# A change to a kernel

A Trainium2 kernel in raw Bass. Each change is traced through the code before it is run; then its result is given, and at the end why.

## The inputs

From the reference program:

~~~python
kernel_name = 'mk_macaron_d1_jaxref_r4_767e16'
_drawn_inputs = setup_inputs
def setup_inputs(seed: int=0):
    np.random.seed(seed)
    _w = jnp.asarray
    def _L0_attn_setup():
        import jax, jax.numpy as jnp
        import numpy as np
        EMBED = 256
        HEADS = 16
        key = jax.random.key(seed)
        ks = jax.random.split(key, 6)
        N, S = (1, 1024)
        half = EMBED // 2
        x = jax.random.normal(ks[0], (N, S, EMBED), dtype=jnp.float32)
        Wq = jax.random.normal(ks[1], (half, half), dtype=jnp.float32) * 0.02
        Wk = jax.random.normal(ks[2], (half, half), dtype=jnp.float32) * 0.02
        Wv = jax.random.normal(ks[3], (half, half), dtype=jnp.float32) * 0.02
        Wo = jax.random.normal(ks[4], (EMBED, half), dtype=jnp.float32) * 0.02
        bo = jnp.zeros((EMBED,), dtype=jnp.float32)
        return {'x': x, 'Wq': Wq, 'Wk': Wk, 'Wv': Wv, 'Wo': Wo, 'bo': bo}
    _L0_attn_in = _L0_attn_setup()
    def _L0_ffn_setup():
        import jax, jax.numpy as jnp
        import numpy as np
        B, N, D = (4, 512, 256)
        SPARSITY = 0.01
        key = jax.random.key(seed)
        k1, k2, k3 = jax.random.split(key, 3)
        x = jax.random.normal(k1, (B, N, D), dtype=jnp.float32)
        spatial = jax.random.normal(k2, (D, D), dtype=jnp.float32) * 0.02
        freq = jnp.fft.fft(spatial, axis=-1)
        k = int(D * SPARSITY)
        mag = jnp.abs(freq)
        kth = jax.lax.top_k(mag, k)[0][:, -1:]
        w_sparse = jnp.where(mag >= kth, freq, 0.0 + 0j)
        bias = jax.random.normal(k3, (D,), dtype=jnp.float32) * 0.01
        return {'x': x, 'w_freq_real': jnp.real(w_sparse).astype(jnp.float32), 'w_freq_imag': jnp.imag(w_sparse).astype(jnp.float32), 'bias': bias}
    _L0_ffn_in = _L0_ffn_setup()
    _d = {'L0_attn_x': _L0_attn_in['x'], 'L0_attn_Wq': _L0_attn_in['Wq'], 'L0_attn_Wk': _L0_attn_in['Wk'], 'L0_attn_Wv': _L0_attn_in['Wv'], 'L0_attn_Wo': _L0_attn_in['Wo'], 'L0_attn_bo': _L0_attn_in['bo'], 'L0_ffn_w_freq_real': _L0_ffn_in['w_freq_real'], 'L0_ffn_w_freq_imag': _L0_ffn_in['w_freq_imag'], 'L0_ffn_bias': _L0_ffn_in['bias']}
    _x0 = _d['L0_attn_x']
    _d['L0_attn_x'] = jax.random.normal(jax.random.fold_in(jax.random.key(seed), 1), (8, 512, 256), dtype=_x0.dtype)
    del _x0
    return _d
def setup_inputs(seed=0):
    import zlib
    import numpy as np
    out = dict(_drawn_inputs(seed))
    spreads = {'L0_attn_bo': (0.0, 0.1)}
    factors = {'L0_attn_Wq': 8.0,
     'L0_attn_Wk': 8.0,
     'L0_attn_Wv': 8.0,
     'L0_attn_Wo': 8.0,
     'L0_ffn_bias': 6.884}
    for name, (base, spread) in spreads.items():
        noise = np.random.default_rng([zlib.crc32(name.encode()), seed]).standard_normal(out[name].shape)
        drawn = base * np.exp(spread * noise) if base else spread * noise
        out[name] = jnp.asarray(drawn.astype(out[name].dtype))
    for name, factor in factors.items():
        out[name] = (out[name] * factor).astype(out[name].dtype)
    return out
~~~

## The kernel

This version passes the check below. Parts that the changes do not touch are left out, as marked.

~~~python
import concourse.bass as bass
from concourse import mybir
from contextlib import ExitStack
F32 = mybir.dt.float32
BF16 = mybir.dt.bfloat16
I32 = mybir.dt.int32
ALU = mybir.AluOpType
ACT = mybir.ActivationFunctionType
AX = mybir.AxisListType
B, S, E = 8, 512, 256
H, Dh = 16, 8
HD = H * Dh
P = 128
T = S // P
C = E // P
PARTS = 3
TERMS = PARTS * PARTS
SROW = TERMS * Dh
ROWS = SROW + PARTS
EPS = 1e-5
SCORE_SCALE = 1.0 / float(E // H) ** 0.5
SAFE_SCORE = 60.0
SAFE_PRODUCT = (SAFE_SCORE / SCORE_SCALE) ** 2 / 1.05
NORM_POWER = -0.5
QUADS = 16
PAIRS = 2 * QUADS
# ... lines 27 to 34 stand in the diff
PRE_NAMES = [n for v in PREFIX.values() for n in v]
PROLOGUE, EPILOGUE = -1, B
def static(v):
    return isinstance(v, int)
def ring_base(it):
    if static(it) and it <= 0:
        return 0 if it == PROLOGUE else NPRE
    if static(it) and it == EPILOGUE:
        return ring_base(B - 1) + NSUF
    return it * (NPRE + NSUF) + (NPRE - NSUF)
def jobs_of(it):
    pre = not (static(it) and it >= B - 1)
    suf = not (static(it) and it <= 0)
    return [(s, name) for s in range(QUADS)
            for name in (SUFFIX.get(s, []) if suf else []) + (PREFIX.get(s, []) if pre else [])]
def evac_count(name, it):
    return ring_base(it) + [n for _, n in jobs_of(it)].index(name) + 1
def quad_units(s):
    g, par, kt = s // 8, (s % 8) // 4, s % 4
    return g, par, kt, [8 * g + 2 * j + par for j in range(4)]
def build_macaron(nc, x, wq_t, wk_t, wv_t, wo_rows, w_re, w_im, bias, cos_tab, sin_tab, ident_in,
# ... lines 56 to 63 stand in the diff
            return ctx.enter_context(nc.sbuf_tensor(name, shape, dt))
        def sem(name):
            return ctx.enter_context(nc.semaphore(name))
        ident = sb("ident", [P, P])
        head_ones = sb("head_ones", [P, 32], BF16)
        cos_sb = sb("cos_sb", [P, C, E])
        sin_sb = sb("sin_sb", [P, C, E])
        nsin_sb = sb("nsin_sb", [P, C, E])
        wre_sb = sb("wre_sb", [P, C, E])
        wim_sb = sb("wim_sb", [P, C, E])
        are_t = sb("are_t", [P, C, E])
        aim_t = sb("aim_t", [P, C, E])
        half_ffn = sb("half_ffn", [P, C, E])
        wq_sb = sb("wq_sb", [P, HD])
        wk_sb = sb("wk_sb", [P, HD])
        wv_sb = sb("wv_sb", [P, HD])
        wo_sb = sb("wo_sb", [P, 2, E])
        bias_raw = sb("bias_raw", [P, E])
        half_bias = sb("half_bias", [P, E])
        power = sb("power", [P, T])
        x_in = [sb(f"x_in{i}", [P, T, E]) for i in range(2)]
        x1 = [sb(f"x1_{i}", [P, T, E]) for i in range(2)]
        x2 = sb("x2", [P, T, E])
        x_out = sb("x_out", [P, T, E])
        xh = sb("xh", [P, T, E])
        lh = sb("lh", [P, T, HD])
        stats = [sb(f"stats{i}", [P, T, 6]) for i in range(3)]
# ... lines 91 to 97 stand in the diff
        rest = sb("rest", [P, S])
        sq_q = sb("sq_q", [P, S], BF16)
        sq_k = sb("sq_k", [P, S], BF16)
        QS = [sb(f"QS{i}", [P, H, S], BF16) for i in range(2)]
        KS = [sb(f"KS{i}", [P, H, S], BF16) for i in range(2)]
        VS = [sb(f"VS{i}", [P, T, H, COL]) for i in range(2)]
        probs = [sb(f"probs{i}", [P, 2, S]) for i in range(PRING)]
        ot_t = sb("ot_t", [P, S // 32, 32])
        recip = sb("recip", [P, S // 32, 2])
        on = sb("on", [P, S // 32, 32])
        otn = [sb(f"otn{g}", [P, S]) for g in range(2)]
        norms = sb("norms", [64, 1])
        norm_row = sb("norm_row", [1, 64])
        norm_prod = sb("norm_prod", [1, H])
        worst = sb("worst", [1, 1])
        safe = sb("safe", [1, 1], I32)
        neg_max = sb("neg_max", [P, T, H])
        shift = sb("shift", [H, PARTS, S], BF16)
        shift_rest = sb("shift_rest", [H, S])
        ones_row = sb("ones_row", [H, S], BF16)
# ... lines 118 to 124 stand in the diff
        ks_ones = sem("ks_ones")
        consts_set = sem("consts_set")
        bias_set = sem("bias_set")
        nsin_set = sem("nsin_set")
        ffn_mm = sem("ffn_mm")
        ffn_copied = sem("ffn_copied")
        misc_ready = sem("misc_ready")
        evacuated = sem("evacuated")
        stats_done = [sem(f"stats_done{i}") for i in range(3)]
        mv_done = [sem(f"mv_done{i}") for i in range(3)]
        veps_done = [sem(f"veps_done{i}") for i in range(3)]
        rstd_done = [sem(f"rstd_done{i}") for i in range(3)]
        normed = [sem(f"normed{i}") for i in range(3)]
        xb_done = sem("xb_done")
        x2b_done = sem("x2b_done")
# ... lines 140 to 149 stand in the diff
        max_used = sem("max_used")
        maxT_ready = sem("maxT_ready")
        shift_step = sem("shift_step")
        shift_ready = sem("shift_ready")
        shift_loaded = sem("shift_loaded")
# ... lines 155 to 160 left out
        out_stored = sem("out_stored")
        block = ctx.enter_context(nc.Block())
        def wait(eng, s, value):
            if static(value) and value <= 0:
                return
            eng.wait_ge(s, value)
        def wait_alone(eng, s, value):
            if not static(value):
                value = eng.to_reg(value)
                eng.wait_ge(ones_set, 1)
            wait(eng, s, value)
        def iterations(eng, body):
            body(0, 0)
            with eng.Fori(1, B - 1, 2) as i:
                body(i, 1)
                body(i + 1, 0)
            body(B - 1, 1)
        def is_first(it):
            return static(it) and it == 0
        def is_last(it):
            return static(it) and it == B - 1
        @block.sync
        def _(sp):
# ... lines 184 to 220 stand in the diff
                    sp.dma_start(KS[i][SROW + j:SROW + j + 1, :, :], ones_row[:, :]).then_inc(ks_ones, 16)
            stack_parts(0, 0, PROLOGUE)
            shift_rows(0, 0)
            def body(it, par):
                if not (static(it) and it + 2 >= B):
                    wait_alone(sp, evacuated, ring_base(it))
# ... lines 227 to 236 stand in the diff
                body(i + 1, 0)
# ... lines 238 to 244 stand in the diff
            nc.gpsimd.memset(power[:, :], NORM_POWER).then_inc(consts_set, 1)
            for i in range(2):
                nc.gpsimd.memset(VS[i][:, :, :, :], 0.0).then_inc(consts_set, 1)
            pool.wait_ge(consts_set, 3)
            for i in range(2):
                for par in range(2):
                    nc.gpsimd.memset(VS[i][:, :, par::2, DEN + Dh * par:DEN + Dh * (par + 1)], 1.0).then_inc(consts_set, 1)
# ... lines 252 to 259 stand in the diff
                wait(pool, veps_done[k], b + 1)
                nc.gpsimd.tensor_tensor(rstd[k][:, :], veps[k][:, :], power[:, :], ALU.pow).then_inc(rstd_done[k], 1)
            def add_bias(buf, done):
                nc.gpsimd.tensor_tensor(buf[:, :, :], buf[:, :, :],
                                        half_bias[:, :].unsqueeze(1).to_broadcast([P, T, E]), ALU.add).then_inc(done, 1)
            def norm0(b, par):
                rstd_of(0, b)
                wait(pool, normed[0], b + 1)
                add_bias(x_in[par], xb_done)
            def prefix(b):
                rstd_of(1, b)
                for parts, sq, step in ((qp, sq_q, qp_step), (kp, sq_k, kp_step)):
                    wait(pool, step, 3 * b + 1)
                    nc.gpsimd.tensor_tensor(sq[:, :], parts[:, 0, :], parts[:, 0, :], ALU.mult).then_inc(sq_done, 1)
            def suffix_norm(b):
# ... lines 275 to 282 stand in the diff
                if not is_first(it):
                    suffix_norm(it - 1)
                if not is_last(it):
                    prefix(it + 1)
                if tail:
                    norm0(it + 2, par)
            body(0, 0)
            with pool.Fori(1, B - 3, 2) as i:
                body(i, 1)
                body(i + 1, 0)
            for it in range(B - 3, B):
                body(it, it % 2, tail=it + 2 < B)
# ... lines 295 to 308 stand in the diff
            act.wait_ge(ffn_mm, 2)
            nc.scalar.copy(aim_t[:, :, :], scores[0][:, 1, :].rearrange("p (c e) -> p c e", c=C)).then_inc(ffn_copied, 1)
            act.wait_ge(ffn_mm, 3)
            nc.scalar.mul(half_ffn[:, :, :], scores[1][:, 0, :].rearrange("p (c e) -> p c e", c=C),
                          0.5 / E).then_inc(ffn_copied, 1)
            def body(b, par):
                for u in range(PAIRS):
                    wait(act, scores_ready, PAIRS * b + u + 1)
                    wait(act, quad_done, QUADS * b + (u - PRING) // 2 + 1)
                    nc.scalar.activation(probs[u % PRING][:, :, :], scores[u % 2][:, :, :], ACT.Exp,
                                         scale=SCORE_SCALE).then_inc(exp_done, 1)
            iterations(act, body)
# ... lines 321 to 375 stand in the diff
                        last = nc.tensor.transpose(bank[:, t * P:(t + 1) * P], lh[:, t, :], ident[:, :])
                elif name in ("QT", "KT"):
                    after("LT")
                    last = mm(bank[:, :], (wq_sb if name == "QT" else wk_sb)[:, :], leftT[:, :], start=True, stop=True)
                elif name == "V":
                    for t in range(T):
                        last = mm(bank[:, t * HD:(t + 1) * HD], leftT[:, t * P:(t + 1) * P], wv_sb[:, :],
                                  start=True, stop=True)
                elif name == "N":
                    wait_alone(pe, sq_done, 2 * (b + 1))
                    mm(bank[0:32, :], head_ones[:, :], sq_q[:, :], start=True, stop=True)
                    last = mm(bank[32:64, :], head_ones[:, :], sq_k[:, :], start=True, stop=True)
                elif name == "NT":
                    after("N")
# ... lines 390 to 406 stand in the diff
                    wait(pe, evacuated, ring_base(b))
                if s % 8 == 0:
                    wait(pe, ot_taken, 2 * b + g - 1)
                wait(pe, exp_done, PAIRS * b + 2 * s + 2)
                for j, h in enumerate(heads):
                    last = mm(ot[g][COL * j:COL * (j + 1), :], VS[par][:, kt, h, :],
                              probs[(2 * s + j // 2) % PRING][:, j % 2, :], start=s % 8 == 0, stop=s % 8 == 7)
                last.then_inc(quad_done, 1)
            def maxima(b, par, base):
                wait_alone(pe, guard_step, 3 * (b + 1))
# ... lines 417 to 424 stand in the diff
                            if n >= 2:
                                wait(pe, max_used, H * T * b + n - 1)
                            mm(misc[n % 2][:, :], QS[par][0:SROW, h, t * P:(t + 1) * P], KS[par][0:SROW, h, :],
                               start=True, stop=True).then_inc(max_ready, 1)
                    wait(pe, max_used, H * T * (b + 1))
                    for t in range(T):
                        last = mm(misc[0][0:H, t * P:(t + 1) * P], neg_max[:, t, :], ident[:, :], start=True, stop=True)
                    last.then_inc(maxT_ready, 1)
                    wait(pe, shift_step, 3 * b + 2)
                with pe.Else():
                    pe.sem_inc(max_ready, H * T)
                    pe.sem_inc(maxT_ready, 1)
            def run_jobs(it, s):
                for n, (at, name) in enumerate(jobs_of(it)):
# ... lines 439 to 449 stand in the diff
            def body(it, par):
                for s in range(QUADS):
                    for u in (2 * s + 2, 2 * s + 3):
# ... lines 453 to 459 stand in the diff
                    run_jobs(it, s)
                    if s == GUARD_SLOT and not is_last(it):
                        maxima(it + 1, 1 - par, ring_base(it) + len(jobs_of(it)))
            iterations(pe, body)
            for s in range(QUADS):
                run_jobs(EPILOGUE, s)
        @block.vector
# ... lines 467 to 476 stand in the diff
                last.then_inc(mv_done[k], 1)
            def norm_apply(k, src, dst, width, b):
                wait(dve, rstd_done[k], b + 1)
                for t in range(T):
                    last = nc.vector.tensor_scalar(dst[:, t, 0:width], src[:, t, 0:width], mv[k][:, t, 0:1],
                                                   rstd[k][:, t:t + 1], ALU.subtract, ALU.mult)
# ... lines 483 to 492 stand in the diff
                wait(dve, step, 3 * b + 2)
                nc.vector.tensor_copy(parts[:, 1, :], rest[:, :]).then_inc(step, 1)
                wait(dve, step, 3 * b + 3)
                return nc.vector.tensor_tensor(parts[:, 2, :], rest[:, :], parts[:, 1, :], ALU.subtract)
# ... lines 497 to 527 stand in the diff
                    for r in range(2):
                        last = nc.vector.tensor_copy(
                            VS[par][:, :, r::2, Dh * r:Dh * (r + 1)],
                            bank[:, :].rearrange("p (t h r d) -> p t h r d", t=T, r=2, d=Dh)[:, :, :, r, :])
                    last.then_inc(evacuated, 1)
                elif name == "N":
                    nc.vector.reduce_max(norms[:, :], bank[0:64, :], AX.X).then_inc(evacuated, 1)
                elif name == "NT":
                    nc.vector.tensor_copy(norm_row[:, :], bank[0:1, 0:64]).then_inc(evacuated, 1)
                    wait(dve, evacuated, base + n + 1)
                    nc.vector.tensor_tensor(norm_prod[:, :], norm_row[:, 0:H], norm_row[:, 32:32 + H], ALU.mult).then_inc(guard_step, 1)
# ... lines 539 to 542 left out
            def normalize(b, g):
                wait(dve, quad_done, QUADS * b + 8 * (g + 1))
                nc.vector.transpose(ot_t[:, :, :].rearrange("p c r -> p (c r)"), ot[g][:, :]).then_inc(ot_taken, 1)
                wait(dve, ot_taken, 2 * b + g + 1)
                nc.vector.reciprocal(recip[:, :, :], ot_t[:, :, DEN::Dh]).then_inc(ot_step, 1)
                wait(dve, ot_step, 4 * b + 2 * g + 1)
                nc.vector.tensor_tensor(on[:, :, 0:DEN].rearrange("p c (r d) -> p c r d", d=Dh),
                                        ot_t[:, :, 0:DEN].rearrange("p c (r d) -> p c r d", d=Dh),
                                        recip[:, :, :].unsqueeze(3).to_broadcast([P, S // 32, 2, Dh]),
                                        ALU.mult).then_inc(ot_step, 1)
                wait(dve, ot_step, 4 * b + 2 * g + 2)
                nc.vector.transpose(otn[g][:, :], on[:, :, :].rearrange("p c r -> p (c r)")).then_inc(otn_ready, 1)
            def guard(b):
                wait_alone(dve, guard_step, 3 * (b + 1))
                wait_alone(dve, shift_loaded, 48 * b)
                small = dve.value_load(safe[0:1, 0:1], min_val=0, max_val=1)
                with dve.If(small == 0):
                    for n in range(H * T):
                        wait(dve, max_ready, H * T * b + n + 1)
                        nc.vector.tensor_reduce(neg_max[:, n % T, n // T:n // T + 1], misc[n % 2][:, :], AX.X, ALU.max,
                                                negate=True).then_inc(max_used, 1)
                    wait(dve, maxT_ready, b + 1)
                    bank = misc[0][0:H, :]
                    nc.vector.tensor_copy(shift[:, 0, :], bank).then_inc(shift_step, 1)
                    wait(dve, shift_step, 3 * b + 1)
                    nc.vector.tensor_tensor(shift_rest[:, :], bank, shift[:, 0, :], ALU.subtract).then_inc(shift_step, 1)
                    wait(dve, shift_step, 3 * b + 2)
                    nc.vector.tensor_copy(shift[:, 1, :], shift_rest[:, :]).then_inc(shift_step, 1)
                    wait(dve, shift_step, 3 * b + 3)
                    nc.vector.tensor_tensor(shift[:, 2, :], shift_rest[:, :], shift[:, 1, :], ALU.subtract).then_inc(shift_ready, 1)
# ... lines 573 to 599 stand in the diff
                        normalize(it - 1, 1)
                    if s == 8:
                        normalize(it, 0)
                    run_jobs(it, par, s)
                    if s == GUARD_SLOT - 1 and tail:
                        norm0(it + 2, par)
                    if s == GUARD_SLOT and not is_last(it):
                        guard(it + 1)
            body(0, 0)
            with dve.Fori(1, B - 3, 2) as i:
                body(i, 1)
                body(i + 1, 0)
            for it in range(B - 3, B):
                body(it, it % 2, tail=it + 2 < B)
            normalize(B - 1, 1)
            for s in range(QUADS):
                run_jobs(EPILOGUE, 0, s)
def kernel(L0_attn_x, L0_attn_Wq, L0_attn_Wk, L0_attn_Wv, L0_attn_Wo, L0_attn_bo,
           L0_ffn_w_freq_real, L0_ffn_w_freq_imag, L0_ffn_bias):
    import numpy as np
    import concourse.bacc as bacc
    from concourse.bass_utils import run_bass_kernel_spmd
    wo_rows = np.zeros((2, P, E), np.float32)
    wo = np.asarray(L0_attn_Wo)
    for h in range(H):
        g, j, par = h // 8, (h % 8) // 2, h % 2
        r = COL * j + Dh * par
        wo_rows[g, r:r + Dh, :] = wo[:, h * Dh:(h + 1) * Dh].T
    wo_rows[0, DEN, :] = np.asarray(L0_attn_bo)
    angle = 2.0 * np.pi * (np.outer(np.arange(E), np.arange(E)) % E) / E
    head_ones = np.zeros((P, 32), np.float32)
    head_ones[np.arange(P), np.arange(P) // Dh] = 1.0
    import ml_dtypes
    arrays = {
        "x": np.ascontiguousarray(L0_attn_x),
        "wq_t": np.ascontiguousarray(np.asarray(L0_attn_Wq).T),
        "wk_t": np.ascontiguousarray(np.asarray(L0_attn_Wk).T),
        "wv_t": np.ascontiguousarray(np.asarray(L0_attn_Wv).T),
        "wo_rows": wo_rows,
        "w_re": np.ascontiguousarray(L0_ffn_w_freq_real),
        "w_im": np.ascontiguousarray(L0_ffn_w_freq_imag),
# ... lines 641 to 653 left out
~~~

## The check

Each version is built for the chip and then run in the instruction-level simulator with its race detector on. The run must end, and the outputs must be finite and agree with the reference within bounds. A version can fail by a data race, a semaphore race, a deadlock, NaN or inf, wrong values, a read of memory that it has not written, or a refusal by the build. The simulator fills memory that was never written with NaN and refuses most reads of bytes that still belong to an earlier tile.

## Change 1, to the kernel above

~~~diff
--- before.py
+++ after.py
@@ -27,8 +27,10 @@
 PRING = 4
 COL = 32
 DEN = 16
-PREFIX = {0: ["T1a", "T1b"], 2: ["F1a", "F1b"], 5: ["LT"], 6: ["QT", "KT"], 7: ["V"], 9: ["N"], 10: ["NT"]}
-SUFFIX = {1: ["WOa", "WOb"], 4: ["T3a", "T3b"], 7: ["F2a"], 8: ["F2b"]}
+PREFIX = {0: ["T1_0", "T1_1"], 1: ["F1_0", "F1_1"], 2: ["F1_2", "F1_3"], 4: ["LT"], 5: ["QT"], 6: ["KT"],
+          8: ["V"], 10: ["N"], 11: ["NT"]}
+SUFFIX = {3: ["WO_0"], 4: ["WO_1"], 5: ["WO_2"], 6: ["WO_3"], 9: ["T3_0"], 10: ["T3_1"],
+          11: ["F2_0"], 12: ["F2_1"], 13: ["F2_2"], 14: ["F2_3"]}
 GUARD_SLOT = 12
 NPRE = sum(len(v) for v in PREFIX.values())
 NSUF = sum(len(v) for v in SUFFIX.values())
@@ -56,8 +58,8 @@
                   head_ones_in, out):
     x_v = x.rearrange("b (p t) e -> b p (t e)", t=T)
     out_v = out.rearrange("b (p t) e -> b p (t e)", t=T)
-    q_scr = nc.dram_tensor("q_scr", [H, PARTS * Dh, S], BF16, kind="Internal").ap()
-    k_scr = nc.dram_tensor("k_scr", [H, TERMS * Dh, S], BF16, kind="Internal").ap()
+    q_scr = nc.dram_tensor("q_scr", [HD, PARTS, S], BF16, kind="Internal").ap()
+    k_scr = nc.dram_tensor("k_scr", [HD, PARTS, PARTS, S], BF16, kind="Internal").ap()
     ctx = ExitStack()
     with ctx:
         def sb(name, shape, dt=F32):
@@ -91,7 +93,7 @@
         mv = [sb(f"mv{i}", [P, T, 2]) for i in range(3)]
         veps = [sb(f"veps{i}", [P, T]) for i in range(3)]
         rstd = [sb(f"rstd{i}", [P, T]) for i in range(3)]
-        xT = sb("xT", [P, C, S])
+        xT = sb("xT", [P, T, C, P])
         leftT = sb("leftT", [P, S])
         qp = sb("qp", [P, PARTS, S], BF16)
         kp = sb("kp", [P, PARTS, S], BF16)
@@ -118,7 +120,9 @@
         scores = [ctx.enter_context(nc.psum_tensor(f"scores{i}", [P, 2, S], F32)) for i in range(2)]
         ot = [ctx.enter_context(nc.psum_tensor(f"ot{i}", [P, S], F32)) for i in range(2)]
         misc = [ctx.enter_context(nc.psum_tensor(f"misc{i}", [P, S], F32)) for i in range(2)]
-        spec_loaded = sem("spec_loaded")
+        re_loaded = sem("re_loaded")
+        im_loaded = sem("im_loaded")
+        ident_loaded = sem("ident_loaded")
         small_loaded = sem("small_loaded")
         x_loaded = [sem(f"x_loaded{i}") for i in range(2)]
         ones_set = sem("ones_set")
@@ -140,10 +144,8 @@
         qp_step = sem("qp_step")
         kp_step = sem("kp_step")
         sq_done = sem("sq_done")
-        q_stored = sem("q_stored")
-        k_stored = sem("k_stored")
-        qs_loaded = sem("qs_loaded")
-        ks_loaded = sem("ks_loaded")
+        parts_stored = [sem(f"parts_stored{g}") for g in range(2)]
+        rows_loaded = [sem(f"rows_loaded{g}") for g in range(2)]
         guard_step = sem("guard_step")
         shift_zero = sem("shift_zero")
         max_ready = sem("max_ready")
@@ -184,37 +186,43 @@
             def load_x(b, par):
                 sp.dma_start(x_in[par][:, :, :].rearrange("p t e -> p (t e)"), x_v[b]).then_inc(x_loaded[par], 16)
             def stack_parts(b, par, it):
-                wait_alone(sp, evacuated, evac_count("QT", it))
-                wait_alone(sp, qs_loaded, 48 * b)
-                for i in range(PARTS):
-                    sp.dma_start(q_scr[:, i * Dh:(i + 1) * Dh, :], qp[:, i, :]).then_inc(q_stored, 16)
-                wait_alone(sp, evacuated, evac_count("KT", it))
-                wait_alone(sp, ks_loaded, 16 * b)
-                for j in range(PARTS):
-                    for i in range(PARTS):
-                        r = (PARTS * j + i) * Dh
-                        sp.dma_start(k_scr[:, r:r + Dh, :], kp[:, j, :]).then_inc(k_stored, 16)
+                for g in range(2):
+                    half = slice(64 * g, 64 * (g + 1))
+                    heads = slice(8 * g, 8 * (g + 1))
+                    wait_alone(sp, evacuated, evac_count("QT", it))
+                    wait_alone(sp, rows_loaded[g], 96 * b)
+                    sp.dma_start(q_scr[half], qp[half, :, :]).then_inc(parts_stored[g], 16)
+                    wait_alone(sp, evacuated, evac_count("KT", it))
+                    sp.dma_start(k_scr[half].rearrange("r i j s -> r i (j s)"),
+                                 kp[half, :, :].rearrange("r j s -> r (j s)").unsqueeze(1)
+                                 .to_broadcast([64, PARTS, PARTS * S])).then_inc(parts_stored[g], 16)
                 wait_alone(sp, quad_done, QUADS * (b - 1))
-                wait_alone(sp, q_stored, 48 * (b + 1))
-                for j in range(PARTS):
-                    r = j * PARTS * Dh
-                    sp.dma_start(QS[par][r:r + PARTS * Dh, :, :],
-                                 q_scr.rearrange("h r s -> r h s")).then_inc(qs_loaded, 16)
-                wait_alone(sp, k_stored, 144 * (b + 1))
-                sp.dma_start(KS[par][0:SROW, :, :], k_scr.rearrange("h r s -> r h s")).then_inc(ks_loaded, 16)
+                for g in range(2):
+                    half = slice(64 * g, 64 * (g + 1))
+                    heads = slice(8 * g, 8 * (g + 1))
+                    wait_alone(sp, parts_stored[g], 32 * (b + 1))
+                    for j in range(PARTS):
+                        r = j * PARTS * Dh
+                        sp.dma_start(QS[par][r:r + PARTS * Dh, heads, :],
+                                     q_scr[half].rearrange("(h d) i s -> (d i) h s", d=Dh)).then_inc(rows_loaded[g], 16)
+                        sp.dma_start(KS[par][r:r + PARTS * Dh, heads, :],
+                                     k_scr[half, :, j, :].rearrange("(h d) i s -> (d i) h s", d=Dh)).then_inc(rows_loaded[g], 16)
             def shift_rows(b, par):
                 wait_alone(sp, shift_ready, b + 1)
                 for j in range(PARTS):
                     sp.dma_start(QS[par][SROW + j:SROW + j + 1, :, :], shift[:, j, :]).then_inc(shift_loaded, 16)
             def store_out(b, it):
-                wait_alone(sp, evacuated, evac_count("F2b", it))
-                sp.dma_start(out_v[b], x_out[:, :, :].rearrange("p t e -> p (t e)")).then_inc(out_stored, 16)
+                for i in range(2):
+                    wait_alone(sp, evacuated, evac_count(f"F2_{2 * i + 1}", it))
+                    sp.dma_start(out_v[b][:, 2 * i * E:2 * (i + 1) * E],
+                                 x_out[:, 2 * i:2 * i + 2, :].rearrange("p t e -> p (t e)")).then_inc(out_stored, 16)
+            sp.sem_inc(out_stored, 32)
+            sp.dma_start(wre_sb[:, :, :], w_re.rearrange("(c p) e -> p c e", p=P)).then_inc(re_loaded, 16)
+            sp.dma_start(wim_sb[:, :, :], w_im.rearrange("(c p) e -> p c e", p=P)).then_inc(im_loaded, 16)
             load_x(0, 0)
-            sp.dma_start(wre_sb[:, :, :], w_re.rearrange("(c p) e -> p c e", p=P)).then_inc(spec_loaded, 16)
-            sp.dma_start(wim_sb[:, :, :], w_im.rearrange("(c p) e -> p c e", p=P)).then_inc(spec_loaded, 16)
             sp.dma_start(bias_raw[:, :], bias.partition_broadcast(P)).then_inc(small_loaded, 16)
+            sp.dma_start(wo_sb[:, :, :], wo_rows.rearrange("g p e -> p g e")).then_inc(small_loaded, 16)
             load_x(1, 1)
-            sp.dma_start(wo_sb[:, :, :], wo_rows.rearrange("g p e -> p g e")).then_inc(small_loaded, 16)
             sp.wait_ge(ones_set, 1)
             for i in range(2):
                 for j in range(PARTS):
@@ -227,10 +235,10 @@
                     load_x(it + 2, par)
                 if not is_last(it):
                     stack_parts(it + 1, 1 - par, it)
+                if not is_last(it):
+                    shift_rows(it + 1, 1 - par)
                 if not is_first(it):
                     store_out(it - 1, it)
-                if not is_last(it):
-                    shift_rows(it + 1, 1 - par)
             body(0, 0)
             with sp.Fori(1, B - 3, 2) as i:
                 body(i, 1)
@@ -238,7 +246,7 @@
             for it in range(B - 3, B):
                 body(it, it % 2)
             store_out(B - 1, EPILOGUE)
-            sp.wait_ge(out_stored, 16 * B)
+            sp.wait_ge(out_stored, 32 * (B + 1))
         @block.gpsimd
         def _(pool):
             nc.gpsimd.memset(ones_row[:, :], 1.0).then_inc(ones_set, 1)
@@ -252,8 +260,6 @@
             nc.gpsimd.memset(on[:, :, :], 0.0).then_inc(consts_set, 1)
             pool.wait_ge(consts_set, 8)
             nc.gpsimd.memset(on[:, :, DEN:DEN + 1], 1.0).then_inc(consts_set, 1)
-            pool.wait_ge(small_loaded, 16 * 7)
-            nc.gpsimd.tensor_scalar(half_bias[:, :], bias_raw[:, :], 0.5, None, ALU.mult).then_inc(bias_set, 1)
             def rstd_of(k, b):
                 wait_alone(pool, mv_done[k], b + 1)
                 nc.gpsimd.tensor_scalar(veps[k][:, :], mv[k][:, :, 1], EPS, None, ALU.add).then_inc(veps_done[k], 1)
@@ -275,8 +281,12 @@
                 rstd_of(2, b)
                 wait(pool, normed[2], b + 1)
                 add_bias(x2, x2b_done)
+            rstd_of(0, 0)
+            pool.wait_ge(small_loaded, 16 * 6)
+            nc.gpsimd.tensor_scalar(half_bias[:, :], bias_raw[:, :], 0.5, None, ALU.mult).then_inc(bias_set, 1)
             pool.wait_ge(bias_set, 1)
-            norm0(0, 0)
+            pool.wait_ge(normed[0], 1)
+            add_bias(x_in[0], xb_done)
             prefix(0)
             norm0(1, 1)
             def body(it, par, tail=True):
@@ -295,14 +305,14 @@
             suffix_norm(B - 1)
         @block.scalar
         def _(act):
-            act.dma_start(cos_sb[:, :, :], cos_tab.rearrange("(c p) e -> p c e", p=P)).then_inc(spec_loaded, 16)
-            act.dma_start(sin_sb[:, :, :], sin_tab.rearrange("(c p) e -> p c e", p=P)).then_inc(spec_loaded, 16)
-            act.dma_start(ident[:, :], ident_in).then_inc(small_loaded, 16)
+            act.dma_start(cos_sb[:, :, :], cos_tab.rearrange("(c p) e -> p c e", p=P)).then_inc(re_loaded, 16)
+            act.dma_start(sin_sb[:, :, :], sin_tab.rearrange("(c p) e -> p c e", p=P)).then_inc(im_loaded, 16)
+            act.dma_start(ident[:, :], ident_in).then_inc(ident_loaded, 16)
             act.dma_start(head_ones[:, :], head_ones_in).then_inc(small_loaded, 16)
             act.dma_start(wq_sb[:, :], wq_t).then_inc(small_loaded, 16)
             act.dma_start(wk_sb[:, :], wk_t).then_inc(small_loaded, 16)
             act.dma_start(wv_sb[:, :], wv_t).then_inc(small_loaded, 16)
-            act.wait_ge(spec_loaded, 64)
+            act.wait_ge(im_loaded, 32)
             nc.scalar.mul(nsin_sb[:, :, :], sin_sb[:, :, :], -1.0).then_inc(nsin_set, 1)
             act.wait_ge(ffn_mm, 1)
             nc.scalar.copy(are_t[:, :, :], scores[0][:, 0, :].rearrange("p (c e) -> p c e", c=C)).then_inc(ffn_copied, 1)
@@ -321,55 +331,38 @@
         @block.tensor
         def _(pe):
             mm = nc.tensor.matmul
-            pe.wait_ge(spec_loaded, 64)
-            for m in range(C):
-                o = scores[0][:, 0, m * E:(m + 1) * E]
-                for c in range(C):
-                    mm(o, wre_sb[:, c, m * P:(m + 1) * P], cos_sb[:, c, :], start=c == 0, stop=False)
-                for c in range(C):
-                    last = mm(o, wim_sb[:, c, m * P:(m + 1) * P], sin_sb[:, c, :], start=False, stop=c == C - 1)
-            last.then_inc(ffn_mm, 1)
+            def spectral(o, pieces):
+                for m in range(C):
+                    for k, (lhsT, rhs) in enumerate(pieces):
+                        for c in range(C):
+                            last = mm(o[:, m * E:(m + 1) * E], lhsT[:, c, m * P:(m + 1) * P], rhs[:, c, :],
+                                      start=(k, c) == (0, 0), stop=(k, c) == (1, C - 1))
+                last.then_inc(ffn_mm, 1)
+            pe.wait_ge(re_loaded, 32)
+            pe.wait_ge(im_loaded, 32)
+            spectral(scores[0][:, 0, :], [(wre_sb, cos_sb), (wim_sb, sin_sb)])
             pe.wait_ge(nsin_set, 1)
-            for m in range(C):
-                o = scores[0][:, 1, m * E:(m + 1) * E]
-                for c in range(C):
-                    mm(o, wim_sb[:, c, m * P:(m + 1) * P], cos_sb[:, c, :], start=c == 0, stop=False)
-                for c in range(C):
-                    last = mm(o, wre_sb[:, c, m * P:(m + 1) * P], nsin_sb[:, c, :], start=False, stop=c == C - 1)
-            last.then_inc(ffn_mm, 1)
-            pe.wait_ge(ffn_copied, 2)
-            for m in range(C):
-                o = scores[1][:, 0, m * E:(m + 1) * E]
-                for c in range(C):
-                    mm(o, are_t[:, c, m * P:(m + 1) * P], cos_sb[:, c, :], start=c == 0, stop=False)
-                for c in range(C):
-                    last = mm(o, aim_t[:, c, m * P:(m + 1) * P], nsin_sb[:, c, :], start=False, stop=c == C - 1)
-            last.then_inc(ffn_mm, 1)
-            pe.wait_ge(small_loaded, 16 * 7)
-            pe.wait_ge(consts_set, 9)
+            spectral(scores[0][:, 1, :], [(wim_sb, cos_sb), (wre_sb, nsin_sb)])
             def job(name, n, base, b, it):
                 bank = misc[n % 2]
                 def after(done):
                     (wait_alone if name == "NT" else wait)(pe, evacuated, evac_count(done, it))
-                wait(pe, evacuated, base + n - 1)
-                if name in ("T1a", "T1b", "T3a", "T3b"):
-                    c = "ab".index(name[-1])
-                    k = 0 if name[1] == "1" else 2
-                    wait(pe, normed[k], b + 1)
-                    for t in range(T):
-                        last = nc.tensor.transpose(bank[:, t * P:(t + 1) * P], xh[:, t, c * P:(c + 1) * P], ident[:, :])
-                elif name in ("F1a", "F1b", "F2a", "F2b"):
-                    after("T1b" if name[1] == "1" else "T3b")
-                    for t in (0, 1) if name[-1] == "a" else (2, 3):
+                (wait_alone if name in ("N", "NT") else wait)(pe, evacuated, base + n - 1)
+                kind, i = name[:2], int(name[-1]) if "_" in name else 0
+                if kind in ("T1", "T3"):
+                    wait(pe, normed[0 if kind == "T1" else 2], b + 1)
+                    for t in range(2):
                         for c in range(C):
-                            last = mm(bank[:, (t % 2) * E:(t % 2 + 1) * E], xT[:, c, t * P:(t + 1) * P],
-                                      half_ffn[:, c, :], start=c == 0, stop=c == C - 1)
-                elif name in ("WOa", "WOb"):
+                            last = nc.tensor.transpose(bank[:, (C * t + c) * P:(C * t + c + 1) * P],
+                                                       xh[:, 2 * i + t, c * P:(c + 1) * P], ident[:, :])
+                elif kind in ("F1", "F2"):
+                    after(("T1" if kind == "F1" else "T3") + f"_{i // 2}")
+                    for c in range(C):
+                        last = mm(bank[:, 0:E], xT[:, i, c, :], half_ffn[:, c, :], start=c == 0, stop=c == C - 1)
+                elif kind == "WO":
                     wait(pe, otn_ready, 2 * (b + 1))
-                    for t in (0, 1) if name[-1] == "a" else (2, 3):
-                        for g in range(2):
-                            last = mm(bank[:, (t % 2) * E:(t % 2 + 1) * E], otn[g][:, t * P:(t + 1) * P],
-                                      wo_sb[:, g, :], start=g == 0, stop=g == 1)
+                    for g in range(2):
+                        last = mm(bank[:, 0:E], otn[g][:, i * P:(i + 1) * P], wo_sb[:, g, :], start=g == 0, stop=g == 1)
                 elif name == "LT":
                     wait(pe, normed[1], b + 1)
                     for t in range(T):
@@ -390,17 +383,19 @@
                     last = mm(bank[0:1, 0:64], norms[:, :], ident[0:64, 0:64], start=True, stop=True)
                 last.then_inc(misc_ready, 1)
             def score_pair(b, par, u):
-                _, _, kt, heads = quad_units(u // 2)
+                g, _, kt, heads = quad_units(u // 2)
+                if u in (0, PAIRS // 2):
+                    rows_ready(b, g)
                 wait(pe, exp_done, PAIRS * b + u - 1)
                 for i in range(2):
                     h = heads[2 * (u % 2) + i]
                     last = mm(scores[u % 2][:, i, :], KS[par][0:ROWS, h, kt * P:(kt + 1) * P],
                               QS[par][0:ROWS, h, :], start=True, stop=True)
                 last.then_inc(scores_ready, 1)
-            def rows_ready(b):
-                wait(pe, qs_loaded, 48 * (b + 1))
-                wait(pe, ks_loaded, 16 * (b + 1))
-                wait(pe, shift_loaded, 48 * (b + 1))
+            def rows_ready(b, g):
+                wait(pe, rows_loaded[g], 96 * (b + 1))
+                if g == 0:
+                    wait(pe, shift_loaded, 48 * (b + 1))
             def value_quad(b, par, s):
                 g, p, kt, heads = quad_units(s)
                 if s == 0:
@@ -417,8 +412,8 @@
                 small = pe.value_load(safe[0:1, 0:1], min_val=0, max_val=1)
                 with pe.If(small == 0):
                     wait(pe, evacuated, base)
-                    wait(pe, qs_loaded, 48 * (b + 1))
-                    wait(pe, ks_loaded, 16 * (b + 1))
+                    wait(pe, rows_loaded[0], 96 * (b + 1))
+                    wait(pe, rows_loaded[1], 96 * (b + 1))
                     for h in range(H):
                         for t in range(T):
                             n = h * T + t
@@ -439,11 +434,16 @@
                     if at == s:
                         b = it + 1 if name in PRE_NAMES else it - 1
                         job(name, n, ring_base(it), b, it)
+            pe.wait_ge(ident_loaded, 16)
+            run_jobs(PROLOGUE, 0)
+            pe.wait_ge(ffn_copied, 2)
+            spectral(scores[1][:, 0, :], [(are_t, cos_sb), (aim_t, nsin_sb)])
             pe.wait_ge(ffn_copied, 3)
-            for s in range(QUADS):
+            pe.wait_ge(small_loaded, 16 * 6)
+            pe.wait_ge(consts_set, 9)
+            for s in range(1, QUADS):
                 run_jobs(PROLOGUE, s)
             maxima(0, 0, ring_base(0))
-            rows_ready(0)
             pe.wait_ge(ks_ones, 96)
             score_pair(0, 0, 0)
             score_pair(0, 0, 1)
@@ -453,7 +453,6 @@
                         if u < PAIRS:
                             score_pair(it, par, u)
                     if s == QUADS - 1 and not is_last(it):
-                        rows_ready(it + 1)
                         score_pair(it + 1, 1 - par, 0)
                         score_pair(it + 1, 1 - par, 1)
                     value_quad(it, par, s)
@@ -467,10 +466,11 @@
         def _(dve):
             def got(n, base):
                 wait(dve, misc_ready, base + n + 1)
-            def norm_stats(k, src, width, b):
-                for t in range(T):
-                    last = nc.vector.bn_stats(stats[k][:, t, :], src[:, t, 0:E])
-                last.then_inc(stats_done[k], 1)
+            def norm_stats(k, src, t):
+                ins = nc.vector.bn_stats(stats[k][:, t, :], src[:, t, :])
+                if t == T - 1:
+                    ins.then_inc(stats_done[k], 1)
+            def norm_moments(k, b):
                 wait_alone(dve, stats_done[k], b + 1)
                 for t in range(T):
                     last = nc.vector.bn_aggr(mv[k][:, t, :], stats[k][:, t, :])
@@ -483,10 +483,13 @@
                 last.then_inc(normed[k], 1)
             def norm0(b, par):
                 wait(dve, x_loaded[par], 8 * (b - par) + 16)
-                norm_stats(0, x_in[par], E, b)
+                for t in range(T):
+                    norm_stats(0, x_in[par], t)
+                norm_moments(0, b)
                 norm_apply(0, x_in[par], xh, E, b)
-            def split(bank, parts, step, b, stored):
-                wait(dve, stored[0], stored[1])
+            def split(bank, parts, step, b):
+                wait(dve, rows_loaded[0], 96 * b)
+                wait(dve, rows_loaded[1], 96 * b)
                 nc.vector.tensor_copy(parts[:, 0, :], bank[:, :]).then_inc(step, 1)
                 wait(dve, step, 3 * b + 1)
                 nc.vector.tensor_tensor(rest[:, :], bank[:, :], parts[:, 0, :], ALU.subtract).then_inc(step, 1)
@@ -497,31 +500,27 @@
             def evacuate(name, n, base, b, par):
                 bank = misc[n % 2]
                 got(n, base)
-                if name in ("T1a", "T1b", "T3a", "T3b"):
-                    c = "ab".index(name[-1])
-                    nc.vector.tensor_copy(xT[:, c, :], bank[:, :]).then_inc(evacuated, 1)
-                elif name in ("F1a", "F1b"):
-                    t = 0 if name[-1] == "a" else 2
+                kind, i = name[:2], int(name[-1]) if "_" in name else 0
+                tile = bank[:, 0:E]
+                if kind in ("T1", "T3"):
+                    nc.vector.tensor_copy(xT[:, 2 * i:2 * i + 2, :, :],
+                                          bank[:, :].rearrange("p (t c q) -> p t c q", t=2, c=C)).then_inc(evacuated, 1)
+                elif kind == "F1":
                     wait(dve, xb_done, b + 1)
-                    nc.vector.tensor_tensor(x1[par][:, t:t + 2, :], bank[:, :].rearrange("p (t e) -> p t e", t=2),
-                                            x_in[par][:, t:t + 2, :], ALU.add).then_inc(evacuated, 1)
-                elif name in ("WOa", "WOb"):
-                    t = 0 if name[-1] == "a" else 2
-                    nc.vector.tensor_tensor(x2[:, t:t + 2, :], bank[:, :].rearrange("p (t e) -> p t e", t=2),
-                                            x1[par][:, t:t + 2, :], ALU.add).then_inc(evacuated, 1)
-                elif name in ("F2a", "F2b"):
-                    t = 0 if name[-1] == "a" else 2
+                    nc.vector.tensor_tensor(x1[par][:, i, :], tile, x_in[par][:, i, :], ALU.add).then_inc(evacuated, 1)
+                elif kind == "WO":
+                    nc.vector.tensor_tensor(x2[:, i, :], tile, x1[par][:, i, :], ALU.add).then_inc(evacuated, 1)
+                elif kind == "F2":
                     wait(dve, x2b_done, b + 1)
-                    wait(dve, out_stored, 16 * b)
-                    nc.vector.tensor_tensor(x_out[:, t:t + 2, :], bank[:, :].rearrange("p (t e) -> p t e", t=2),
-                                            x2[:, t:t + 2, :], ALU.add).then_inc(evacuated, 1)
+                    wait(dve, out_stored, 32 * (b + 1))
+                    nc.vector.tensor_tensor(x_out[:, i, :], tile, x2[:, i, :], ALU.add).then_inc(evacuated, 1)
                 elif name == "LT":
                     nc.vector.tensor_copy(leftT[:, :], bank[:, :]).then_inc(evacuated, 1)
                 elif name == "QT":
                     wait(dve, sq_done, 2 * b)
-                    split(bank, qp, qp_step, b, (q_stored, 48 * b)).then_inc(evacuated, 1)
+                    split(bank, qp, qp_step, b).then_inc(evacuated, 1)
                 elif name == "KT":
-                    split(bank, kp, kp_step, b, (k_stored, 144 * b)).then_inc(evacuated, 1)
+                    split(bank, kp, kp_step, b).then_inc(evacuated, 1)
                 elif name == "V":
                     if not (static(b) and b < 2):
                         wait(dve, quad_done, QUADS * (b - 1))
@@ -573,27 +572,32 @@
                 with dve.Else():
                     dve.sem_inc(shift_step, 3)
                     dve.sem_inc(max_used, H * T)
-                    nc.vector.memset(shift[:, :, :], 0.0).then_inc(shift_ready, 1)
+                    nc.vector.memset(shift[:, :, :].bitcast(I32), 0).then_inc(shift_ready, 1)
             def run_jobs(it, par, s):
                 for n, (at, name) in enumerate(jobs_of(it)):
                     if at != s:
                         continue
                     b = it + 1 if name in PRE_NAMES else it - 1
                     evacuate(name, n, ring_base(it), b, 1 - par)
-                    if name == "F1b":
-                        wait(dve, evacuated, evac_count(name, it))
-                        norm_stats(1, x1[1 - par], HD, b)
-                        norm_apply(1, x1[1 - par], lh, HD, b)
-                    if name == "WOb":
-                        wait(dve, evacuated, evac_count(name, it))
-                        norm_stats(2, x2, E, b)
-                        norm_apply(2, x2, xh, E, b)
+                    for kind, k, src in (("F1", 1, x1[1 - par]), ("WO", 2, x2)):
+                        if name[:2] != kind:
+                            continue
+                        i = int(name[-1])
+                        for t in ([i - 1] if i else []) + ([i] if i == T - 1 else []):
+                            wait(dve, evacuated, evac_count(f"{kind}_{t}", it))
+                            norm_stats(k, src, t)
+                        if i == T - 1:
+                            norm_moments(k, b)
+                            if k == 1:
+                                norm_apply(k, src, lh, HD, b)
+                            else:
+                                norm_apply(k, src, xh, E, b)
             dve.wait_ge(consts_set, 9)
             norm0(0, 0)
             for s in range(QUADS):
                 run_jobs(PROLOGUE, 1, s)
+            guard(0)
             norm0(1, 1)
-            guard(0)
             def body(it, par, tail=True):
                 for s in range(QUADS):
                     if s == 0 and not is_first(it):
~~~

### Trace

1. Hunks in diff order.
- PREFIX/SUFFIX: jobs become per-tile (T1_0..F1_3, WO_0..F2_3) and move slots; GUARD_SLOT stays 12.
- q_scr/k_scr get head-dim-major shapes; xT becomes [P, T, C, P].
- Semaphores: re_loaded, im_loaded, ident_loaded, parts_stored[2], rows_loaded[2].
- SP: stack_parts by halves, store_out in two DMAs, out_stored pre-incremented by 32, load order, shift_rows before store_out.
- Pool: half_bias moves after rstd_of(0, 0). Act: load semaphores.
- PE: spectral helper, per-tile jobs, rows_ready(b, g), prologue order.
- DVE: per-tile statistics, split waits, per-tile evacuation, int32 memset of shift, guard(0) before norm0(1, 1).

2. Ring arithmetic. NPRE = 2+2+2+1+1+1+1+1+1 = 12 and NSUF = 4+2+4 = 10. ring_base: 0, 12, then 24 at it=1 (22+2), 46 at it=2, 156 at it=7, 166 for the epilogue. All are even, so `misc[n % 2]` keeps alternating across iterations, and `wait(... evacuated, base + n - 1)` asks for job n-2 of the same bank. Closed by parity.

3. Could the guard deadlock? `maxima(it + 1, 1 - par, ring_base(it) + len(jobs_of(it)))` is called at slot 12, while F2_2 and F2_3 sit in slots 13 and 14. In the `pe.If(small == 0)` arm, `wait(pe, evacuated, base)` would ask for jobs that PE issues only later, which hangs. Is that arm taken? SAFE_PRODUCT = (60/0.25)²/1.05 ≈ 54857. q and k elements have standard deviation about 0.16·√128 ≈ 1.8, so the largest squared norm over 8 dimensions is near 100 and the product near 10⁴. The lines computing `safe` are left out, but with its evident meaning the arm is not entered; the Else arm waits for nothing. Latent only on these inputs.

4. Scratch path. q_scr rows (h d), parts i: `"(h d) i s -> (d i) h s"` has strides d = 3S and i = S, mergeable. For k_scr[:, :, j, :], d = 9S and i = 3S, mergeable. Row d·3+i of block j gives q_i·k_j, all nine terms. Counts: parts_stored[g] rises 32 per batch, rows_loaded[g] 3·2·16 = 96, and the waits are 32(b+1) and 96(b+1). Each wait is for the complete total. Refilling qp and kp waits for both rows_loaded at 96·b, which lies behind the stores. Rewriting q_scr waits rows_loaded[g] 96·b. The loads into QS/KS wait `quad_done, QUADS * (b - 1)`, so batch b-2 has finished with that parity. Closed.

5. rows_ready in score_pair: u=0 gives g=0, u=16 gives g=1; heads of quads 0..7 are 0..7, of quads 8..15 are 8..15, matching `heads = slice(8 * g, 8 * (g + 1))`. Shift rows are awaited at g=0 for all heads.

6. out_stored: 32 initially, plus 32 per batch. F2 of batch b waits 32(b+1): b=0 needs 32, b=7 needs 256, and the end waits 288 = 32·9. The first half store of b begins after F2_1; F2_2's wait for the same value was already satisfied at F2_0. Store half i covers tiles 2i and 2i+1, which F2_{2i+1} completes. Closed.

7. Startup. small_loaded has bias, wo, head_ones, wq, wk, wv: six, hence 96. Third spectral waits ffn_copied 2; F1 waits ffn_copied 3 first. ident is awaited before T1. Pool does prefix(0) before norm0(1, 1), so sq_done for N arrives before DVE's guard(0) needs guard_step. No cycle. The memset view is [16, 3, 256] int32, whole words of zero, which the Trainium skill's VectorE page describes as a legal form.

8. xT and xh with new slots. T1 fills both halves in slot 0; F1 reads in 1 and 2; T3 overwrites in 9 and 10; F2 reads in 11 to 14. xh: T1 reads in slot 0, WO_3 writes in slot 6, T3 reads in 9 and 10, norm0(it+2) writes after slot 11. Each overwrite on DVE follows the evacuation of its readers. Statistics run t=0 at i=1, t=1 at i=2, t=2 and 3 at i=3, each behind its evacuated count. Closed.

9. x1 with new slots. Buffers: `x1 = [sb(f"x1_{i}", [P, T, E]) for i in range(2)]`, unchanged. DVE calls `evacuate(name, n, ring_base(it), b, 1 - par)` with b = it+1 for prefix names and it-1 for suffix names, so both use x1[1-par]. F1 does `x1[par][:, i, :]` as output; WO does `x2[:, i, :], tile, x1[par][:, i, :]` as input. Does WO of it-1 still come before F1 of it+1? Before the change WO stood in slot 1 and F1 in slot 2. Now F1_0/F1_1 are in slot 1, F1_2/F1_3 in slot 2, and WO_0..WO_3 in slots 3 to 6.

10. By hand. Prologue: run_jobs(PROLOGUE, 1, s), 1-par = 0, F1 for b=0 writes x1_0. it=0: par=0, F1 for b=1 writes x1_1. it=1: par=1, slots 1 and 2 run F1 for b=2 into x1_0; slots 3 to 6 run WO for b=0, which adds x1_0, now batch 2's residual. Middle, it=4: F1 for b=5 fills x1_1, then WO for b=3 reads x1_1 holding batch 5. it=6: F1 of b=7 fills x1_1, then WO of b=5 reads it. it=7 has no prefix, so batch 6 is right, and so is batch 7 in the epilogue. Batches 0 to 5 get another batch's residual.

11. Is that instead a race or a hang? Both accesses are DVE instructions in program order, with statistics waits on `evacuated` for F1_3 between them, so the order is fixed and wrong rather than open. Values are finite and written. x is order one and independent per batch, so the error is order one.

12. Weighing. The guard hang in step 3 needs the unsafe arm, which these inputs should not reach. The x1 overwrite is certain on every schedule and replaces the residual of six of eight batches. The forecast is a run that ends with finite, wrong outputs.

Verdict before the run: it gives wrong values (chance of passing: 3 in 100).

### Result

The version deadlocked.

~~~text
DeadlockException: Deadlock detected!
simulate(): machine quiescent with 12 timeline(s) still parked — deadlock:
  Core 0: DVE waits for PL, PL waits for DVE.
  The program has branches, so an instruction said to be still to come may never run.
  Core 0: DVE is stuck at I-4002 (TensorScalarPtr, kernel.py:481): rstd_done1 (Sem125) is 2 and must be >= 3. PL I-439 (TensorTensor, kernel.py:267) would add 1, but comes 6 instructions after I-428, where PL is stuck; 3 more instructions would add to it.
  Core 0: PL is stuck at I-428 (TensorScalarPtr, kernel.py:265): mv_done2 (Sem120) is 0 and must be >= 1. DVE I-4066 (BNStatsAggregate, kernel.py:476) would add 1, but comes 33 instructions after I-4002, where DVE is stuck; 5 more instructions would add to it.
  Core 0: SP is stuck at I-5722 (FusedRegOps
~~~

## Trying a fix

DVE waits for rstd_done1 >= 3: the `norm_apply(1, ...)` of batch 2, reached after F1_3 in slot 2 of iteration 1. Pool's third increment comes from `prefix(it + 1)`, but Pool runs `suffix_norm(it - 1)` first and is stuck there on mv_done2 >= 1. DVE raises that only after WO_3, now in slot 6. The new SUFFIX slots turned WO-before-F1 into F1-before-WO. The SP line is cut. The same turn causes the x1 overwrite of steps 9 and 10. One repair is to put every WO tile before its F1 tile, and WO_3 before F1_3; swapping Pool's calls would leave x1 overwritten. F2_2 and F2_3 likewise slipped behind the guard in slot 12, whose `wait(pe, evacuated, base)` counts them (step 3); they move to slot 12.

~~~diff
--- before.py
+++ after.py
@@ -30,6 +30,6 @@
 PREFIX = {0: ["T1_0", "T1_1"], 1: ["F1_0", "F1_1"], 2: ["F1_2", "F1_3"], 4: ["LT"], 5: ["QT"], 6: ["KT"],
           8: ["V"], 10: ["N"], 11: ["NT"]}
-SUFFIX = {3: ["WO_0"], 4: ["WO_1"], 5: ["WO_2"], 6: ["WO_3"], 9: ["T3_0"], 10: ["T3_1"],
-          11: ["F2_0"], 12: ["F2_1"], 13: ["F2_2"], 14: ["F2_3"]}
+SUFFIX = {1: ["WO_0", "WO_1"], 2: ["WO_2", "WO_3"], 9: ["T3_0"], 10: ["T3_1"],
+          11: ["F2_0", "F2_1"], 12: ["F2_2", "F2_3"]}
 GUARD_SLOT = 12
 NPRE = sum(len(v) for v in PREFIX.values())
~~~

`jobs_of` lists suffix jobs first within a slot, so WO_0 and WO_1 precede F1_0 and F1_1, and WO_2 and WO_3 precede F1_2 and F1_3. Pool's order then fits, and each x1 tile is read before its overwrite, two ring jobs apart, which `evacuated` orders. NSUF stays 10. T1 still reads xh before WO_3's normalization, and F2 precedes the guard. The main risk is a fault in iterations that the first run never reached. Chance of passing: 87 in 100.

The patched version passed the check.

The pass confirms that the loop runs through with right values. It does not test the move of F2 by itself, since the guard's unsafe arm was likely never entered, and the patched version was not run on a chip. The patch cures the cycle and the x1 overwrite. It gives up the one-tile-per-slot spread of WO and of F2: each now fills two slots in place of four. Moving GUARD_SLOT to 14 was another place to mend the guard.

## Why change 1 failed

The deciding rule comes from the code: two in-order streams hang when each waits for a signal that the other sends only after its own wait. Before the change WO stood in slot 1, ahead of F1 in slot 2, which matched Pool's order; iteration 0 has no suffix, so the new order did no harm there. A chip would hang too: the Trainium skill's PSUM page calls the VectorE and GpSimdE queues strict FIFO.

The trace in hindsight. Step 7 is the miss. Its "No cycle." holds for the startup, which the run got through, but it matched Pool against DVE only there, and no step did so for the loop body. Step 11 then dismissed a hang although step 10 had already set F1 before WO in iteration 1. The unchanged lines `suffix_norm(it - 1)` then `prefix(it + 1)`, set beside the new slots, showed the cycle. Step 12's "a run that ends" falls with it, and so does its claim that the residual of six batches is replaced on every schedule: DVE stops before any `WO` job.

The `x1` overwrite of steps 9 and 10 follows from the code, and the count of six batches would hold for a run that went on. In this run `F1` of batch 2 did overwrite `x1_0`, but DVE stopped before `WO` of batch 0 could read it, so no wrong value was seen.

Step 3's hang in the guard arm was not run either. In the patched version all F2 jobs stand in slots 11 and 12, and PE issues those of slot 12 before it calls `maxima`, so that wait no longer asks for later jobs.

To carry over. When jobs move between slots on one engine, list for a trip with every kind of job the order in which that engine signals each helper engine and waits on it, and compare it with the order of the helper's own waits and signals.
